# A change to a kernel

A Trainium2 kernel in raw Bass. Each change is traced through the code before it is run; then its result is given, and at the end why.

## The inputs

From the reference program:

~~~python
kernel_name = 'mk_perceiver_d1_seqx_r2_0635d6'
~~~

The reference program's inputs, by name, type and shape:

~~~text
x: float32 [32, 32, 1024]
ctx_512: float32 [32, 257, 256]
L0_xattn_Wq: float32 [1024, 1024]
L0_xattn_Wkv_expand: float32 [2048, 256]
L0_xattn_Wout: float32 [1024, 1024]
L0_attn_nu_log: float32 [128]
L0_attn_theta_log: float32 [128]
L0_attn_B_re: float32 [128, 1024]
L0_attn_B_im: float32 [128, 1024]
L0_attn_C_re: float32 [1024, 128]
L0_attn_C_im: float32 [1024, 128]
L0_attn_D: float32 [1024]
L0_ffn_in_gamma: float32 [1024]
L0_ffn_in_beta: float32 [1024]
L0_ffn_agg_w: float32 [1024, 1024]
L0_ffn_agg_b: float32 [1024]
L0_ffn_pn_gamma: float32 [1024]
L0_ffn_pn_beta: float32 [1024]
L0_ffn_d1_w: float32 [1024, 4096]
L0_ffn_d1_b: float32 [4096]
L0_ffn_d2_w: float32 [4096, 1024]
L0_ffn_d2_b: float32 [1024]
L0_ffn_bc_w: float32 [1024, 1024]
L0_ffn_bc_b: float32 [1024]
L0_ffn_gate_w: float32 [1024, 1024]
L0_ffn_gate_b: float32 [1024]
L0_ffn_out_gamma: float32 [1024]
L0_ffn_out_beta: float32 [1024]
~~~

## The kernel

This version passes the check below. Parts that the changes do not touch are left out, as marked.

~~~python
from contextlib import ExitStack
import concourse.bass as bass
from concourse import mybir
F32 = mybir.dt.float32
I32 = mybir.dt.int32
ALU = mybir.AluOpType
ACT = mybir.ActivationFunctionType
AX = mybir.AxisListType
P = 128
BANK = 512
TWO_PI = 6.283185307179586
MASKED = -1.0e38
# ... lines 13 to 17 left out
    def one(self, instruction, by=1):
# ... lines 19 to 26 left out
def build(nc, x, xT, ctxT_d, wkT_d, wvT_d, wqT_d, woT_d, bT_d, cT_d, nu_log, theta_log, Dskip,
          in_gamma, in_beta, agg_w, agg_b, pn_gamma, pn_beta, d1_w, d1_b, d2_w, d2_b,
          bc_w, bc_b, gate_w, gate_b, out_gamma, out_beta, out):
    NB, SQ, D = x.shape
    L = 256
    HEADS = 16
    HD = D // HEADS
    KD, KL = D // P, L // P
    BT = P // SQ
    G = NB // BT
    TG = G // 2
# ... lines 38 to 43 left out
    assert SQ == 32 and P == NST and L == 2 * P and W4 == 256 and H4 == 2 * BANK and TG * P == BANK
    x_t = x.rearrange("b s d -> (b s) d").rearrange("(g p) d -> g p d", p=P)
    out_t = out.rearrange("b s d -> (b s) d").rearrange("(g p) d -> g p d", p=P)
    with ExitStack() as ctx:
        mem = ctx.enter_context(nc.sbuf_tensor("mem", [P, 53200], F32))
# ... lines 49 to 61 left out
        R_O = R_WKV + KL * 2 * D
        R_WO = R_O + G * D
        R_BC = R_WO + KD * D
# ... lines 65 to 69 left out
        oT = shaped(take(G * D, R_O), g=G, k=KD, t=P)
        xcT = [shaped(take(KD * BANK, R_WO + g * KD * BANK), k=KD, t=BANK) for g in range(2)]
        woT = shaped(take(KD * D, R_WO), k=KD, n=D)
        ctxT = [shaped(take(KL * BANK, R_BC + 2 * D + g * KL * BANK), k=KL, t=BANK) for g in range(2)]
        bT = shaped(take(2 * D, R_BC), c=2, k=KD, n=NST)
        cT = shaped(take(2 * D, R_BC + 2 * D), c=2, n=D)
        gw = shaped(take(KD * D, R_WQ), k=KD, n=D)
        kT = shaped(take(4 * D, R_T), c=KD, t=BANK)
        v = shaped(take(4 * D, R_T + 4 * D), t=TG, n=D)
        R_U = R_T + 8 * D
        top[0] = R_U
        qT = shaped(take(4 * D), c=KD, t=BANK)
        soft = [shaped(take(HEADS * SQ), h=HEADS, k=SQ) for _ in range(2)]
        probsT = shaped(take(HEADS * P), h=HEADS, q=P)
        QUAD, TOK = KD // 2, 2 * P
# ... lines 85 to 89 left out
        lo, hi = slice(0, QUAD), slice(QUAD, KD)
        early, late = slice(0, TOK), slice(TOK, BANK)
        x_sum = [[shaped(take(D, R_U + (4 + i) * D), k=QUAD, t=TOK) for i in range(3)],
# ... lines 93 to 97 left out
        x1 = take(D, R_U + 4 * D)
        x1n = take(D, R_U + 5 * D)
# ... lines 100 to 103 left out
        stmp = shaped(take(2 * P), c=2, b=BT, t=SQ)
        R_H = top[0]
        hT = shaped(take(2 * P), c=2, b=BT, t=SQ)
        R_SKIP = top[0]
        dskip = take(D)
        diag = shaped(take(BANK, R_SKIP), t=TG, n=P)
        q_first, q_u2, q_u3 = take(TOK, R_H - TOK), take(TOK, R_H), take(TOK, R_SKIP + BANK)
        soft.append(shaped(take(HEADS * SQ, R_SKIP), h=HEADS, k=SQ))
# ... lines 112 to 122 left out
        last_product = shaped(take(BANK, R_T + D), w=2, m=2 * BT, t=SQ)
        th_old = take(W4, R_T + D + BANK)
        last_weight = shaped(take(2 * SQ, R_T + D + BANK + W4), w=2, t=SQ)
        h_last = shaped(take(2 * NB, R_T + D + BANK + W4 + 2 * SQ), c=2, b=NB)
        last_sum = shaped(take(4 * BT, R_T + D + BANK + W4 + 2 * SQ + 2 * NB), w=2, c=2, b=BT)
        row_pick = take(2 * NB - BT, R_T + D + BANK + W4 + 2 * SQ + 2 * NB + 4 * BT)
# ... lines 129 to 141 left out
        causal = take(SQ)
# ... lines 143 to 149 left out
        rs8 = take(G)
# ... lines 151 to 187 left out
        x2_d = nc.dram_tensor("x2_spill", [G, P, D], F32, kind="Internal").ap()
        gate_d = nc.dram_tensor("gate_spill", [G, P, D], F32, kind="Internal").ap()
        def bank(i, cols=BANK):
            return ps[:, i * BANK:i * BANK + cols]
        TA, TB = bank(0), bank(1)
# ... lines 193 to 209 left out
        wo_in = sem("wo_in")
        b_in, c_in = sem("b_in"), sem("c_in")
        c_negated = sem("c_negated")
        state_zero = sem("state_zero")
        mean_diag, mean_full, xc_ready = sem("mean_diag"), sem("mean_full"), sem("xc_ready")
        v8_ready, rs_ready = sem("v8_ready"), sem("rs_ready")
        proj_full, proj_evac = sem("proj_full"), sem("proj_evac")
        wq_sums, x_sums = sem("wq_sums"), sem("x_sums")
        q_full, q_read = sem("q_full"), sem("q_read")
# ... lines 219 to 221 left out
        dskip_loaded = sem("dskip_loaded")
# ... lines 223 to 226 left out
        o_full, o_evac = sem("o_full"), sem("o_evac")
        s_full, s_read = sem("s_full"), sem("s_read")
        shifted_ready = sem("shifted_ready")
        exp_ready = sem("exp_ready")
        pT_ready = sem("pT_ready")
        y_full, y_read = sem("y_full"), sem("y_read")
        x1n_ready = sem("x1n_ready")
# ... lines 234 to 267 left out
        passed_dve, passed_pe = sem("passed_dve"), sem("passed_pe")
        out_done = sem("out_done")
        block = ctx.enter_context(nc.Block())
        K0, V0, K1, V1, PROJ = 0, KD, 2 * KD, 3 * KD, 4 * KD
        NP = KD // 2
        P1, P6, P7, P5, P2, P4, P3 = range(1, 8)
        U2, U3, C22, U4, C11, C21, C12 = range(1, 8)
        Q_END = 7 * 2 * NP
# ... lines 276 to 282 stand in the diff
        OLD = G - 2
        FIRST = [8, 42, 66, 96, 123]
        GAPS = [(2, 0, 1)] + [(2, 2, 1)] * (STEPS - 1)
        HID_A, HID_B = 11, 18
        def gates_after(step, q):
            first = FIRST[step] + sum(GAPS[step])
            return first + (q + 1) * (FIRST[step + 1] - first) // PIECES
        def half_done(step, q):
# ... lines 291 to 300 left out
        def _(sp):
            sp.dma_start(ctxT[0], ctxT_d[0]).then_inc(ctx_in[0], 16)
            sp.dma_start(x_all[:, 0:TG, :], x_t[0:TG].rearrange("g p d -> p g d")).then_inc(xs_in[0], 16)
# ... lines 304 to 307 left out
            sp.dma_start(x_all[:, TG:G, :], x_t[TG:G].rearrange("g p d -> p g d")).then_inc(xs_in[1], 16)
# ... lines 309 to 312 left out
            for name, w in (("in_g", in_gamma), ("in_b", in_beta), ("agg_b", agg_b), ("pn_g", pn_gamma),
                            ("pn_b", pn_beta), ("d2_b", d2_b), ("bc_b", bc_b)):
                for j in range(NJ):
                    sp.dma_start(packed[name][32 * j:32 * j + 32, :],
                                 w[None, j * W4:(j + 1) * W4].broadcast_to([32, W4])).then_inc(par_loaded, 16)
            sp.wait_ge(q_full, Q_END)
            sp.dma_start(woT, woT_d).then_inc(wo_in, 16)
            sp.dma_start(bT, bT_d).then_inc(b_in, 16)
            sp.dma_start(gw, gate_w).then_inc(gw_loaded, 16)
            sp.wait_ge(proj_full, PROJ)
            sp.dma_start(cT, cT_d).then_inc(c_in, 16)
            def load_resident(r, signal):
# ... lines 325 to 332 stand in the diff
            sp.dma_start(shaped(ring[0], j=2, n=D), agg_w[0]).then_inc(slot_in[0], 16)
            def store_x2(g):
                sp.wait_ge(c_read, 2 * g + 3)
                sp.dma_start(x2_d[g, :, :], x2).then_inc(x2_stored, 16)
            def next_x(g):
# ... lines 338 to 343 stand in the diff
            for i in range(1, G // 2):
                next_x(2 * i)
                store_x2(2 * i - 2)
                next_x(2 * i + 1)
                store_x2(2 * i - 1)
                sp.wait_ge(y_full, 4 * i)
                load_resident(1 + i, res_o)
            sp.wait_ge(y_full, 2 * G)
# ... lines 352 to 357 left out
            for j in range(NJ):
                sp.dma_start(d1_bias[32 * j:32 * j + 32, :],
                             d1_b[None, j * H4:(j + 1) * H4].broadcast_to([32, H4])).then_inc(dbias_loaded, 16)
# ... lines 361 to 389 left out
            sp.dma_start(t_gamma, out_gamma[None, :].broadcast_to([P, D])).then_inc(tail_in, 16)
            sp.dma_start(t_beta, out_beta[None, :].broadcast_to([P, D])).then_inc(tail_in, 16)
# ... lines 392 to 409 left out
        def _(pool):
# ... lines 411 to 420 left out
            quad = shaped(probsT[:, 0, :], j=BT, k=SQ)
            then(nc.gpsimd.memset(quad, 0.0))
            then(nc.gpsimd.affine_select(out=quad, in_=quad, compare_op=ALU.is_ge, fill=MASKED, base=0,
                                         pattern=[[-SQ, BT], [-1, SQ]], channel_multiplier=1))
# ... lines 425 to 434 left out
            for g in range(2):
                tiles = slice(g * TG, (g + 1) * TG)
                pool.wait_ge(v8_ready, g + 1)
                power_of(rs8[:, tiles], veps8[:, tiles], power8[:, tiles]).then_inc(rs_ready, 1)
# ... lines 439 to 445 left out
            pool.wait_ge(q_full, 7 * NP)
# ... lines 447 to 449 left out
            def residual(g, xd=xd):
                pool.wait_ge(var_ready, g + 1)
                power_of(rstd, veps, power).then_inc(rstd_ready, 1)
                if xd is not xd_last and g:
                    pool.wait_ge(c_read, 2 * g + 1)
                pool.wait_ge(x1n_ready, g + 1)
                nc.gpsimd.tensor_tensor(xd, x1n, dskip, ALU.mult).then_inc(xd_half, 1)
                pool.wait_ge(xd_half, g + 1)
                nc.gpsimd.tensor_tensor(xd, xd, x1, ALU.add).then_inc(xd_ready, 1)
            pool.wait_ge(s_full, G)
# ... lines 460 to 462 left out
            ones_where_zero(row_pick[:, NB - BT:NB], 1 - SQ, [[-SQ, BT]]).then_inc(pick_ready, 1)
            pool.wait_ge(dskip_loaded, 16)
            for g in range(G - 1):
                residual(g)
            pool.wait_ge(zv_ready, 1)
            power_of(zscale[:, 0:OLD], vz[:, 0:OLD], powers8[:, 0:OLD]).then_inc(zr_ready, 1)
            residual(G - 1, xd_last)
# ... lines 470 to 480 left out
            for j in range(NJ):
                then(ones_where_zero(spread.rearrange("p g (q s) -> p g q s", q=BT), -32 * j,
                                     [[-BT, G], [-1, BT], [0, SQ]], 0.5))
# ... lines 484 to 492 left out
        def _(act):
# ... lines 494 to 503 left out
            def projected(p, dst):
                act.wait_ge(proj_full, p + 1)
                copy(dst, bank(p % 3)).then_inc(proj_evac, 1)
            def keys(p):
                if p == K1:
                    act.wait_ge(s_full, TG)
                projected(p, kT[:, p % KD, :])
            def values(p):
                if p == V1:
                    act.wait_ge(o_full, 2 * TG)
                t, n = divmod(p % KD, 2)
                projected(p, v[:, t, n * BANK:(n + 1) * BANK])
            def first_product(p):
                act.wait_ge(q_full, 7 * p + P1)
                if p:
                    act.wait_ge(q_read, 7 * (p - 1) + C11)
                copy(q_first, q_bank(p, P1)).then_inc(first_copied, 1)
            def exponentials(t):
# ... lines 522 to 528 stand in the diff
                    copy(oT[:, t, :, 64 * n:64 * n + 64], shaped(bank(4 + n), k=KD, t=64)).then_inc(o_evac, 1)
            for p in range(K0, V0):
                keys(p)
            for p in range(V0, K1):
                values(p)
            first_product(0)
            act.wait_ge(ssm_in, 32)
            nc.scalar.activation(ssm[:, 2:4], ssm[:, 0:2], ACT.Exp).then_inc(ssm_act, 1)
            first_product(1)
            first_product(2)
            act.wait_ge(ssm_arg, 1)
            nc.scalar.activation(ssm[:, 7:8], ssm[:, 4:5], ACT.Exp)
            nc.scalar.activation(ssm[:, 8:9], ssm[:, 5:6], ACT.Sin)
            nc.scalar.activation(ssm[:, 9:10], ssm[:, 5:6], ACT.Sin, scale=0.5).then_inc(ssm_act, 1)
            nc.scalar.activation(scratch, ssm[:, 0:1], ACT.Exp)
            first_product(3)
# ... lines 545 to 556 stand in the diff
            for p in range(K1, V1):
# ... lines 558 to 575 stand in the diff
                for c in range(2):
                    last = nc.scalar.activation(state[0][:, c, :, 16:16 + SQ],
                                                shaped(bank(6)[:, c * P:(c + 1) * P], b=BT, t=SQ),
                                                ACT.Copy, scale=gam)
                last.then_inc(bu_evac, 1)
            act.wait_ge(gam_ready, 1)
            act.wait_ge(const_ready, 2)
            act.sem_inc(bu_evac, 1)
# ... lines 584 to 586 left out
            last = x2_d.rearrange("g (b s) d -> (g b) s d", s=SQ)
            act.wait_ge(pick_ready, 1)
            act.wait_ge(x2_stored, 16 * OLD)
            for j in range(NJ):
                act.dma_start(th_old[32 * j:32 * j + OLD * BT, :], last[0:OLD * BT, SQ - 1, j * W4:(j + 1) * W4])\
# ... lines 592 to 595 left out
            def z_norm(t):
                act.wait_ge(zx_loaded, 16 * t + 16)
                act.wait_ge(zshift_ready, 1 if t < OLD else 2)
                nc.scalar.activation(zst, zst, ACT.Identity, scale=zscale[:, t:t + 1], bias=zshift[:, t:t + 1])\
                    .then_inc(z_ready, 1)
            def tanh(t, tile):
                act.wait_ge(g_read, 2 * t + 4)
                nc.scalar.activation(tile, tile, ACT.Tanh, scale=0.5).then_inc(tanh_ready, 1)
# ... lines 604 to 622 left out
            act.wait_ge(y_read, 2 * G)
# ... lines 624 to 648 left out
            nc.scalar.activation(t_gamma, t_gamma, ACT.Copy, scale=float(D) ** 0.5).then_inc(gamma_ready, 1)
# ... lines 650 to 658 left out
        def _(dve):
# ... lines 660 to 668 left out
            def norm(dst, src, n):
                dve.wait_ge(rstd_ready, n + 1)
                return nc.vector.tensor_scalar(dst, src, mv[:, 0:1], rstd, ALU.subtract, ALU.mult)
# ... lines 672 to 705 left out
            def tile_stats(t):
                if t % TG == 0:
                    dve.wait_ge(xs_in[t // TG], 16)
# ... lines 709 to 713 left out
            def mean_diagonals(g):
                tiles = slice(g * TG, (g + 1) * TG)
                ts(veps8[:, tiles], mv8[:, tiles, 1], LN_EPS, float(HD), ALU.add, ALU.mult).then_inc(v8_ready, 1)
                if g:
                    dve.wait_ge(mean_full, g)
                for t in range(TG):
                    last = ts(diag[:, t, :], ident, mv8[:, g * TG + t, 0:1], None, ALU.mult)
                last.then_inc(mean_diag, 1)
            def centre(g, ks):
                dve.wait_ge(mean_full, g + 1)
                dve.wait_ge(xT_in[g], 16)
                for k in ks:
                    tt(xcT[g][:, k, :], xcT[g][:, k, :], bank((3, 6)[g]), ALU.subtract).then_inc(xc_ready, 1)
# ... lines 727 to 737 left out
            def x_t1(g):
                dve.wait_ge(xc_ready, KD * (g + 1))
                if g:
                    dve.wait_ge(q_full, 7 * (NP - 1) + P1)
                tt(x_sum[g][0], xcT[g][:, lo, late], xcT[g][:, lo, early], ALU.subtract).then_inc(x_sums, 1)
            def x_t2(g):
                dve.wait_ge(x_sums, 4 * g + 1)
                if g:
                    dve.wait_ge(q_full, 7 * (NP - 1) + P7)
# ... lines 747 to 749 left out
            def x_t4(g):
                dve.wait_ge(x_sums, 4 * g + 2)
                if g:
                    dve.wait_ge(q_full, 7 * (NP - 1) + P2)
                tt(x_sum[g][2], xcT[g][:, hi, early], x_sum[g][1], ALU.subtract).then_inc(x_sums, 1)
            def u2(p):
                dve.wait_ge(first_copied, p + 1)
                dve.wait_ge(q_full, 7 * p + P6)
                if p:
                    dve.wait_ge(q_read, 7 * p)
                tt(q_u2, q_first, q_bank(p, P6), ALU.add).then_inc(q_read, 1)
            def u3(p):
                dve.wait_ge(q_full, 7 * p + P7)
# ... lines 763 to 770 stand in the diff
            def u4(p):
                tt(q_u2, q_u2, q_bank(p, P5), ALU.add).then_inc(q_read, 1)
            def quarter11(p):
                dve.wait_ge(q_full, 7 * p + P2)
                tt(qT[:, p % NP, early], q_first, q_bank(p, P2), ALU.add).then_inc(q_read, 1)
            def quarter21(p):
                dve.wait_ge(q_full, 7 * p + P4)
                tt(qT[:, NP + p % NP, early], q_u3, q_bank(p, P4), ALU.add).then_inc(q_read, 1)
            def quarter12(p):
                dve.wait_ge(q_full, 7 * p + P3)
# ... lines 781 to 788 stand in the diff
                for e in range(2):
                    ins = tt(sc[:, e::2, :], shaped(score_bank(t, e), h=HEADS // 2, k=SQ), mask, ALU.add)
                    chain.one(ins) if e == 0 else ins.then_inc(s_read, 1)
                dve.wait_ge(s_read, t + 1)
                then(nc.vector.reduce_max(mx, sc, axis=AX.X))
# ... lines 794 to 806 stand in the diff
                    dve.wait_ge(o_full, 2 * t)
                for j in range(BT):
                    r = slice(32 * j, 32 * j + 32)
                    last = nc.vector.transpose(probsT[r, :, 32 * j:32 * j + SQ], sc[r].rearrange("p h k -> p (h k)"))
                last.then_inc(pT_ready, 1)
            nc.vector.memset(kT[:, 0, :], 0.0).then_inc(warm_ready, 1)
            dve.wait_ge(const_ready, 1)
            for t in range(TG):
# ... lines 815 to 826 left out
            u2(0)
            tile_stats(6)
            u3(0)
# ... lines 830 to 837 left out
            quarter12(0)
            centre(1, range(4))
            u2(1)
            u3(1)
# ... lines 842 to 848 left out
            quarter12(1)
            angles()
            u2(2)
            u3(2)
# ... lines 853 to 858 left out
            quarter12(2)
            x_t1(1)
            u2(3)
            u3(3)
            x_t2(1)
            quarter22(3)
            u4(3)
            x_t3(1)
            x_t4(1)
            quarter11(3)
# ... lines 869 to 906 stand in the diff
            u4(7)
            quarter11(7)
# ... lines 909 to 922 stand in the diff
                    dve.wait_ge(x_loaded, 16 * g + 16)
                dve.wait_ge(y_full, 2 * g + n + 1)
                tt(x1[:, h], x_in[:, h], bank(2 + n), ALU.add).then_inc(y_read, 1)
                dve.wait_ge(y_read, 2 * g + n + 1)
                settled()
                ins = nc.vector.bn_stats(s6[:, n, :], x1[:, h])
                if n == 0:
                    chain.one(ins)
                    return
                then(ins)
# ... lines 933 to 941 stand in the diff
                now, old = slice(16, 16 + SQ), slice(16 - s, 16 - s + SQ)
                to = dst[:, :, :, now] if l < 4 else hT
                then(stt(stmp.rearrange("p c b t -> p (c b) t"),
                         src.rearrange("p c b t -> p (c b) t")[:, :, old], a,
                         src.rearrange("p c b t -> p (c b) t")[:, :, now], ALU.mult, ALU.add))
                chain.one(stt(to[:, 0], src[:, 1, :, old], nb, stmp[:, 0], ALU.mult, ALU.add))
                ins = stt(to[:, 1], src[:, 0, :, old], b, stmp[:, 1], ALU.mult, ALU.add)
# ... lines 949 to 953 left out
            def last_weights():
                nc.vector.memset(last_weight[:, 0, SQ - 1:SQ], 1.0)
                then(nc.vector.memset(last_weight[:, 1, SQ - 1:SQ], 0.0))
                for l in range(5):
                    s = 2 ** l
                    near, far = slice(SQ - s, SQ), slice(SQ - 2 * s, SQ - s)
# ... lines 960 to 964 left out
            def last_state():
                dve.wait_ge(bu_evac, G + 1)
                u = state[0].rearrange("p c b t -> p (c b) t")[:, :, 16:16 + SQ]
                shape = [P, 2, 2 * BT, SQ]
                then(tt(last_product, u[:, None, :, :].broadcast_to(shape),
                        last_weight[:, :, None, :].broadcast_to(shape), ALU.mult))
                then(nc.vector.reduce_sum(last_sum.rearrange("p w c b -> p (w c b)"),
                                          last_product.rearrange("p w m t -> p (w m) t"), axis=AX.X))
                new = slice(NB - BT, NB)
                tt(h_last[:, 0, new], last_sum[:, 0, 0], last_sum[:, 1, 1], ALU.subtract).then_inc(hl_ready, 1)
                tt(h_last[:, 1, new], last_sum[:, 0, 1], last_sum[:, 1, 0], ALU.add).then_inc(hl_ready, 1)
            def add_half(g, n, xd, at):
                h = slice(n * BANK, (n + 1) * BANK)
                dve.wait_ge(c_full, 2 * g + n + 1)
                tt(x2[:, h], xd[:, h], bank(at + n), ALU.add).then_inc(c_read, 1)
# ... lines 980 to 988 left out
            def add_states(g, first):
                dve.wait_ge(xd_ready, g + 1)
                if not first:
                    dve.wait_ge(x2_stored, 16 * g)
                for n in range(2):
                    add_half(g, n, xd, 4)
                state_stats(g)
            def z_variances(lo, hi):
                dve.wait_ge(dve_chain, chain.n)
                ts(vz[:, lo:hi], mvz[:, lo:hi, 1], LN_EPS, None, ALU.add).then_inc(zv_ready, 1)
            def z_shifts(lo, hi, n):
# ... lines 1000 to 1008 stand in the diff
                dve.wait_ge(xd_ready, g)
                residual(g, 0)
                recurrence(g - 1)
                residual(g, 1)
                if g < G - 1:
                    add_states(g - 1, g == 1)
                if g == OLD:
# ... lines 1016 to 1025 left out
            def row_stats(src, factor, eps):
                then(nc.vector.bn_stats(s6f, src))
                st_n.one(tt(s24, s6f[:, None, :].broadcast_to([P, NJ, 6]),
                            group_mask[:, :, None].broadcast_to([P, NJ, 6]), ALU.mult))
                dve.wait_ge(st_full, st_n.n)
                settled()
                then(nc.vector.bn_aggr(mv, bank(7)[:, 0:24]))
# ... lines 1033 to 1041 left out
            then(tt(th, bank(6)[:, 0:W4], th_old, ALU.add))
# ... lines 1043 to 1047 left out
            then(tt(th, bank(6)[:, 0:W4], packed["agg_b"], ALU.add))
            def gate_sum(t, n):
                h = slice(n * BANK, (n + 1) * BANK)
# ... lines 1051 to 1054 left out
                tt(to[:, h], bank(4 + n), gate_bias[:, h], ALU.add).then_inc(g_read, 1)
            def hidden_sum(step, i):
                h = slice(i * BANK, (i + 1) * BANK)
                dve.wait_ge(slot_used, used_to(step, (i + 1) * KD - 1))
                tt(hid[:, h], bank(2 + i), d1_bias[:, h], ALU.add).then_inc(hsum_ready, 1)
# ... lines 1060 to 1066 left out
            for step in range(STEPS):
# ... lines 1068 to 1090 left out
                then(tt(th, bank(6)[:, 0:W4], thb, ALU.add))
# ... lines 1092 to 1094 left out
            for j in range(NJ):
                r = slice(32 * j, 32 * j + 32)
                last = tt(bcast[r, j, :], bank(6)[r, 0:W4], packed["bc_b"][r, :], ALU.add)
            last.then_inc(bc_ready, 1)
            gate_sum(G - 1, 1)
            def gated(t, n):
                h = slice(n * BANK, (n + 1) * BANK)
# ... lines 1102 to 1104 left out
                stt(gate_back[:, t, h], gate_back[:, t, h], 1.0, bank(2 + 2 * (t % 2) + n), ALU.add, ALU.mult)\
# ... lines 1106 to 1124 left out
            def finish(t):
                dve.wait_ge(rs_done, t + 1)
                dve.wait_ge(c_ready, t + 1)
                for n in range(2):
                    h = slice(n * BANK, (n + 1) * BANK)
                    dve.wait_ge(xb_full, 2 * t + n + 1)
                    stt(x_back[:, t, h], t_c[t % 2][:, h], t_rs[t % 2], bank((0, 6)[t % 2] + n), ALU.mult, ALU.add)\
# ... lines 1132 to 1149 left out
        def _(pe):
            A, B = Count(a_full), Count(b_full)
            def four(fulls, free, dst, blocks):
                if not (isinstance(fulls.term, int) and fulls.term + fulls.n == 0):
                    pe.wait_ge(free, fulls.term + fulls.n)
                for i, b in enumerate(blocks):
                    last = nc.tensor.transpose(dst[:, i * P:(i + 1) * P], b, ident)
                fulls.one(last)
# ... lines 1158 to 1161 left out
            def cols(ap, *ks):
                return [ap[:, k * P:(k + 1) * P] for k in ks]
            def product(dst, lhsTs, rhss):
                for k, (l, r) in enumerate(zip(lhsTs, rhss)):
                    last = nc.tensor.matmul(dst, l, r, start=(k == 0), stop=(k == len(lhsTs) - 1))
                return last
            def free_bank(p):
                if p >= 3:
                    pe.wait_ge(proj_evac, p - 2)
            def keys(p):
                c, g = p % KD, p // K1
# ... lines 1173 to 1177 left out
                product(bank(p % 3), [wkT[:, c // 2, k, (c % 2) * P:(c % 2 + 1) * P] for k in range(KL)],
                        [ctxT[g][:, k, :] for k in range(KL)]).then_inc(proj_full, 1)
            def values(p):
                t, n = divmod(p % KD, 2)
                g = p // V1
                if p == V0:
                    pe.wait_ge(wv_in, 16)
                free_bank(p)
                product(bank(p % 3), [ctxT[g][:, k, t * P:(t + 1) * P] for k in range(KL)],
                        [wvT[:, k, n * BANK:(n + 1) * BANK] for k in range(KL)]).then_inc(proj_full, 1)
            def quarter_product(to, w, xs):
                for k in range(QUAD):
                    last = nc.tensor.matmul(to, w[:, k, :], xs[:, k, :], start=k == 0, stop=k == QUAD - 1)
                last.then_inc(q_full, 1)
            def q1(p):
                c, g = p % NP, p // NP
                if g == 0:
                    pe.wait_ge(wq_in[c], 16)
                if c == 0:
                    pe.wait_ge(xc_ready, KD * g + QUAD)
                pe.wait_ge(q_read, 7 * (p - 1) + U4) if p else pe.wait_ge(proj_evac, K1 - 2)
                quarter_product(q_bank(p, P1), wqT[:, c, lo, 0:P], xcT[g][:, lo, early])
            def q6(p):
                c, g = p % NP, p // NP
                pe.wait_ge(wq_sums, 4 * c + 2)
                pe.wait_ge(x_sums, 4 * g + 2)
                pe.wait_ge(q_read, 7 * (p - 1) + C11) if p else pe.wait_ge(proj_evac, K1 - 1)
                quarter_product(q_bank(p, P6), wq_sum[c][1], x_sum[g][1])
            def q7(p):
                c, g = p % NP, p // NP
                pe.wait_ge(wq_sums, 4 * c + 3)
                pe.wait_ge(x_sums, 4 * g + 3)
                if p:
                    pe.wait_ge(q_read, 7 * (p - 1) + C21)
                quarter_product(q_bank(p, P7), wqT[:, c, lo, P:2 * P], xcT[g][:, lo, late])
            def q5(p):
                c, g = p % NP, p // NP
                pe.wait_ge(q_read, 7 * (p - 1) + C12) if p else pe.wait_ge(proj_evac, K1)
                quarter_product(q_bank(p, P5), wq_sum[c][0], x_sum[g][0])
            def q2(p):
                c, g = p % NP, p // NP
                pe.wait_ge(first_copied, p + 1)
                quarter_product(q_bank(p, P2), wqT[:, c, hi, 0:P], xcT[g][:, hi, early])
            def q4(p):
                c, g = p % NP, p // NP
                pe.wait_ge(x_sums, 4 * g + 4)
                pe.wait_ge(q_read, 7 * p + U2)
                quarter_product(q_bank(p, P4), wqT[:, c, hi, P:2 * P], x_sum[g][2])
            def q3(p):
                c, g = p % NP, p // NP
                pe.wait_ge(wq_sums, 4 * c + 4)
                pe.wait_ge(q_read, 7 * p + U3)
                quarter_product(q_bank(p, P3), wq_sum[c][2], xcT[g][:, hi, late])
            def means(g):
# ... lines 1232 to 1255 stand in the diff
                        for r in range(2):
                            pair = slice(64 * r, 64 * r + 64)
                            last = nc.tensor.matmul(bank(4 + r)[64 * e:64 * e + HD, c * 64:(c + 1) * 64],
                                                    v[pair, t % TG, h * HD:(h + 1) * HD], probsT[pair, h, pair],
                                                    start=True, stop=True)
                            if h == HEADS - 1:
                                last.then_inc(o_full, 1)
            pe.wait_ge(warm_ready, 1)
            for n in (BANK, BANK, BANK // 2):
                nc.tensor.matmul(bank(7, n), kT[:, 0, 0:P], kT[:, 0, 0:n], start=True, stop=True)
            pe.wait_ge(const_ready, 1)
            for p in range(K0, V0):
                keys(p)
            values(V0)
            values(V0 + 1)
            means(0)
            for p in range(V0 + 2, K1):
                values(p)
            def rest(p):
                q5(p)
                q2(p)
                q4(p)
                q3(p)
            q1(0)
            q6(0)
            q7(0)
            rest(0)
            q1(1)
            means(1)
# ... lines 1285 to 1321 stand in the diff
            keys(K1 + 1)
            pe.wait_ge(q_read, 7 * 2 * NP)
# ... lines 1324 to 1349 stand in the diff
                bank_b(*cols(x1n, 4, 5, 6, 7))
            def inputs(g):
                pe.wait_ge(bu_evac, g + 1)
                for c in range(2):
                    for k in range(KD):
                        if c == 0 and k == 0:
                            pe.wait_ge(a_free, A.n)
                        if c == 0 and k == 4:
                            pe.wait_ge(b_free, B.n)
                        last = nc.tensor.matmul(bank(6)[:, c * P:(c + 1) * P], bT[:, c, k, :], x1nT[:, k, :],
                                                start=(k == 0), stop=(k == KD - 1))
                last.then_inc(bu_full, 1)
            def outputs(g, first, at=4):
                pe.wait_ge(h_ready, g + 1)
                for n in range(2):
                    if not first:
# ... lines 1366 to 1382 stand in the diff
            for g in range(2, G):
                transpose_x1n(g - 1)
                project(g, 0)
                inputs(g - 1)
                project(g, 1)
                outputs(g - 1, False)
            transpose_x1n(G - 1)
# ... lines 1390 to 1399 left out
            def gates(count):
                for _ in range(count):
# ... lines 1402 to 1409 left out
                    for j in range(NJ):
                        r = slice(32 * j, 32 * j + 32)
                        last = nc.tensor.matmul(bank(4 + n)[r, :], zT[:, k, r], gw[:, k, n * BANK:(n + 1) * BANK],
                                                start=(k == 0), stop=(k == KD - 1))
                    if k == KD - 1:
                        last.then_inc(g_full, 1)
                    if u == 2 * KD - 1 and t + 1 < G:
                        z_transposes(t + 1)
            def stats(n):
                pe.wait_ge(st_in, n)
                nc.tensor.matmul(bank(7)[:, 0:24], same_row, small[:, 107:131], start=True, stop=True)\
# ... lines 1421 to 1427 left out
            def rows_product(n, chunks):
                for c in range(2):
                    k = 2 * n + c
                    for j in range(NJ):
                        last = nc.tensor.matmul(bank(6)[32 * j:32 * j + 32, 0:W4],
# ... lines 1433 to 1435 left out
                return last
            def last_tokens():
                def rows(j):
                    return bank(6)[32 * j:32 * j + 32, 0:W4]
# ... lines 1440 to 1448 left out
                for c in range(2):
                    for j in range(NJ):
                        last = nc.tensor.matmul(rows(j), h_last[:, c, :], cT[:, c, j * W4:(j + 1) * W4],
                                                start=False, stop=(c == 1))
                last.then_inc(cl_full, 1)
# ... lines 1454 to 1472 left out
            for step in range(STEPS):
# ... lines 1474 to 1481 left out
                for q in range(PIECES):
# ... lines 1483 to 1498 left out
                    if q < D1P:
# ... lines 1500 to 1502 left out
                        for j in range(NJ):
                            last = nc.tensor.matmul(bank(2 + i)[32 * j:32 * j + 32, :],
                                                    tT[:, k % 2, 32 * (k // 2):32 * (k // 2) + 32],
                                                    piece[:, j, :], start=(k == 0), stop=(k == KD - 1))
                    else:
# ... lines 1508 to 1512 left out
                        for jj in range(2):
                            j = 2 * jp + jj
                            for n in range(NJ):
                                last = nc.tensor.matmul(bank(6)[32 * n:32 * n + 32, 0:W4],
# ... lines 1517 to 1519 left out
                    if q not in RESIDENT_Q:
                        used.one(last)
# ... lines 1522 to 1526 left out
            for n in range(AGG):
                pe.wait_ge(bc_in[n], 16)
                last = rows_product(n, shaped(bc_slot[n], j=2, n=D))
            last.then_inc(bc_full, 1)
# ... lines 1531 to 1533 left out
            def broadcast(t):
                for n in range(2):
                    if t >= 2:
                        pe.wait_ge(bb_read, 2 * t - 3 + n)
                    nc.tensor.matmul(bank(2 + 2 * (t % 2) + n), spread[:, t, :],
                                     bcast.rearrange("p j n -> p (j n)")[:, n * BANK:(n + 1) * BANK],
                                     start=True, stop=True).then_inc(bb_full, 1)
            def skipped(t):
                pe.wait_ge(x2_in[t], 16)
                for n in range(2):
                    h = slice(n * BANK, (n + 1) * BANK)
                    if t >= 2:
                        pe.wait_ge(fin_ready, 2 * t - 3 + n)
                    to = bank((0, 6)[t % 2] + n)
# ... lines 1548 to 1601 left out
~~~

## The check

Each version is built for the chip and then run in the instruction-level simulator with its race detector on. The run must end, and the outputs must be finite and agree with the reference within bounds. A version can fail by a data race, a semaphore race, a deadlock, NaN or inf, wrong values, a read of memory that it has not written, or a refusal by the build. The simulator fills memory that was never written with NaN and refuses most reads of bytes that still belong to an earlier tile.

## Change 1, to the kernel above

~~~diff
--- before.py
+++ after.py
@@ -276,7 +276,9 @@
         def q_bank(p, product):
             return bank((1, 2, 3, 0)[(7 * p + product - P1) % 4], TOK)
         def score_bank(t, e):
-            return bank((4 if t == 1 else 6) + e, TOK)
+            if t < TG:
+                return bank(4 + 2 * (t // 2) + e)[:, t % 2 * TOK:(t % 2 + 1) * TOK]
+            return bank((4 if t == TG + 1 else 6) + e, TOK)
         RESIDENT_Q = [2, 4, 5, 8, 9, 12, 14, 16, 18, 20, 22, 24, 27, 29]
         STREAMED_Q = [q for q in range(PIECES) if q not in RESIDENT_Q]
         AGG = KD // 2
@@ -325,8 +327,6 @@
                 sp.dma_start(as_piece(resident[r], RESIDENT_Q[r]), piece_source(RESIDENT_Q[r])).then_inc(signal, 16)
             for r in range(2):
                 load_resident(r, res_wkv)
-            sp.wait_ge(pT_ready, 6)
-            sp.dma_start(dskip, Dskip[None, :].broadcast_to([P, D])).then_inc(dskip_loaded, 16)
             sp.wait_ge(s_full, G)
             sp.dma_start(x_in, x_t[0, :, :]).then_inc(x_loaded, 16)
             sp.dma_start(gate_bias, gate_b[None, :].broadcast_to([P, D])).then_inc(gbias_loaded, 16)
@@ -338,6 +338,8 @@
                 sp.wait_ge(y_read, 2 * g)
                 sp.dma_start(x_in, x_t[g, :, :]).then_inc(x_loaded, 16)
             next_x(1)
+            sp.wait_ge(pT_ready, G)
+            sp.dma_start(dskip, Dskip[None, :].broadcast_to([P, D])).then_inc(dskip_loaded, 16)
             sp.wait_ge(o_full, 2 * G)
             for m in (1, 2):
                 sp.dma_start(shaped(ring[m], j=2, n=D), agg_w[m]).then_inc(slot_in[m], 16)
@@ -522,7 +524,7 @@
                 act.wait_ge(shifted_ready, t + 1)
                 if t % TG == 0:
                     act.wait_ge(rs_ready, t // TG + 1)
-                nc.scalar.activation(soft[t % 3], soft[t % 3], ACT.Exp, scale=rs8[:, t:t + 1]).then_inc(exp_ready, 1)
+                nc.scalar.activation(soft[(t + 1) % 3], soft[(t + 1) % 3], ACT.Exp, scale=rs8[:, t:t + 1]).then_inc(exp_ready, 1)
             def attended(t):
                 for n in range(2):
                     act.wait_ge(o_full, 2 * t + n + 1)
@@ -545,12 +547,12 @@
             first_product(4)
             exponentials(0)
             exponentials(1)
-            exponentials(2)
             first_product(5)
             attended(0)
             attended(1)
+            exponentials(2)
+            first_product(6)
             exponentials(3)
-            first_product(6)
             attended(2)
             first_product(7)
             attended(3)
@@ -558,18 +560,16 @@
                 keys(p)
             values(V1)
             values(V1 + 1)
-            exponentials(TG)
-            values(V1 + 2)
-            values(V1 + 3)
-            exponentials(TG + 1)
-            values(V1 + 4)
-            values(V1 + 5)
-            exponentials(TG + 2)
-            attended(TG)
+            exponentials(4)
+            for p in range(V1 + 2, V1 + 6):
+                values(p)
+            exponentials(5)
             values(V1 + 6)
             values(V1 + 7)
-            exponentials(TG + 3)
-            for t in range(TG + 1, G):
+            exponentials(6)
+            attended(4)
+            exponentials(7)
+            for t in range(5, G):
                 attended(t)
             def bu(g):
                 act.wait_ge(bu_full, g + 1)
@@ -763,8 +763,6 @@
                 dve.wait_ge(q_read, 7 * p + U2)
                 tt(q_u3, q_u2, q_bank(p, P7), ALU.add).then_inc(q_read, 1)
             def quarter22(p):
-                if p == NP:
-                    dve.wait_ge(s_full, TG)
                 dve.wait_ge(q_full, 7 * p + P5)
                 dve.wait_ge(q_read, 7 * p + U3)
                 tt(qT[:, NP + p % NP, late], q_u3, q_bank(p, P5), ALU.add).then_inc(q_read, 1)
@@ -781,8 +779,8 @@
                 dve.wait_ge(q_read, 7 * p + U4)
                 tt(qT[:, p % NP, late], q_u2, q_bank(p, P3), ALU.add).then_inc(q_read, 1)
             def shifted(t):
-                dve.wait_ge(s_full, t + 1)
-                sc = soft[t % 3]
+                dve.wait_ge(s_full, t + 2 - t % 2 if t < TG else t + 1)
+                sc = soft[(t + 1) % 3]
                 if t >= 3:
                     dve.wait_ge(pT_ready, t - 2)
                 mask = causal[:, None, :].broadcast_to([P, HEADS // 2, SQ])
@@ -794,13 +792,13 @@
                 tt(sc, sc, mx[:, :, None].broadcast_to([P, HEADS, SQ]), ALU.subtract)\
                     .then_inc(shifted_ready, 1)
             def weights(t):
-                sc = soft[t % 3]
+                sc = soft[(t + 1) % 3]
                 dve.wait_ge(exp_ready, t + 1)
                 then(nc.vector.reduce_sum(rs, sc, axis=AX.X))
                 then(nc.vector.reciprocal(ri, rs))
                 then(tt(sc, sc, ri[:, :, None].broadcast_to([P, HEADS, SQ]), ALU.mult))
             def turned_weights(t):
-                sc = soft[t % 3]
+                sc = soft[(t + 1) % 3]
                 if t == 0:
                     dve.wait_ge(probs_zero, 1)
                 if t:
@@ -869,38 +867,38 @@
             quarter21(3)
             quarter12(3)
             u2(4)
+            u3(4)
             shifted(0)
-            u3(4)
-            shifted(1)
-            shifted(2)
-            weights(0)
             quarter22(4)
             u4(4)
+            shifted(1)
             quarter11(4)
-            turned_weights(0)
+            weights(0)
             quarter21(4)
             quarter12(4)
+            turned_weights(0)
+            u2(5)
+            u3(5)
             weights(1)
-            u2(5)
-            turned_weights(1)
-            u3(5)
-            shifted(3)
             quarter22(5)
             u4(5)
+            turned_weights(1)
             quarter11(5)
+            shifted(2)
             quarter21(5)
+            quarter12(5)
+            shifted(3)
             weights(2)
-            quarter12(5)
-            turned_weights(2)
             u2(6)
             u3(6)
-            weights(3)
+            turned_weights(2)
             quarter22(6)
             u4(6)
-            turned_weights(3)
             quarter11(6)
             quarter21(6)
+            weights(3)
             quarter12(6)
+            turned_weights(3)
             u2(7)
             u3(7)
             quarter22(7)
@@ -909,14 +907,6 @@
             quarter21(7)
             quarter12(7)
             powers()
-            shifted(TG)
-            for t in range(TG, G):
-                if t + 1 < G:
-                    shifted(t + 1)
-                weights(t)
-                turned_weights(t)
-            dve.wait_ge(c_in, 16)
-            nc.vector.tensor_scalar_mul(cT[:, 1, :], cT[:, 1, :], -1.0).then_inc(c_negated, 1)
             def residual(g, n):
                 h = slice(n * BANK, (n + 1) * BANK)
                 if n == 0:
@@ -933,9 +923,8 @@
                 settled()
                 then(nc.vector.bn_aggr(mv, s6))
                 nc.vector.tensor_scalar_add(veps, mv[:, 1:2], LN_EPS).then_inc(var_ready, 1)
-                if g == 0:
-                    dve.wait_ge(o_full, 2 * G)
-                norm(x1n, x1, g).then_inc(x1n_ready, 1)
+                if g:
+                    norm(x1n, x1, g).then_inc(x1n_ready, 1)
             def level(l):
                 s, src, dst = 2 ** l, state[l % 2], state[(l + 1) % 2]
                 a, b, nb = (apow[:, l, i:i + 1] for i in range(3))
@@ -1000,9 +989,25 @@
                 dve.wait_ge(zr_ready, n)
                 then(tt(zshift[:, lo:hi], mvz[:, lo:hi, 0], zscale[:, lo:hi], ALU.mult))
                 ts(zshift[:, lo:hi], zshift[:, lo:hi], -1.0, None, ALU.mult).then_inc(zshift_ready, 1)
+            shifted(4)
+            weights(4)
+            turned_weights(4)
+            shifted(5)
+            weights(5)
+            shifted(6)
+            turned_weights(5)
+            weights(6)
+            shifted(7)
+            residual(0, 0)
+            weights(7)
+            turned_weights(6)
+            residual(0, 1)
+            turned_weights(7)
+            dve.wait_ge(c_in, 16)
+            nc.vector.tensor_scalar_mul(cT[:, 1, :], cT[:, 1, :], -1.0).then_inc(c_negated, 1)
             dve.sem_inc(c_read, 1)
-            residual(0, 0)
-            residual(0, 1)
+            dve.wait_ge(o_full, 2 * G)
+            norm(x1n, x1, 0).then_inc(x1n_ready, 1)
             last_weights()
             for g in range(1, G):
                 bank_b(x1nT[:, 4:8, :])
@@ -1232,24 +1237,28 @@
                 pe.wait_ge(mean_diag, g + 1)
                 nc.tensor.matmul(bank((3, 6)[g]), ones, diag.rearrange("p t n -> p (t n)"), start=True, stop=True)\
                     .then_inc(mean_full, 1)
-            def score(t):
-                pe.wait_ge(q_read, 7 * NP * (t // TG + 1))
-                pe.wait_ge(proj_evac, V0 if t < TG else V1)
-                if t >= 2:
-                    pe.wait_ge(s_read, 1 if t == 2 else t)
-                m = (t % TG) * P
-                for c in range(KD):
+            def score(t, cs=range(KD)):
+                for c in cs:
+                    pe.wait_ge(q_read, 7 * (NP * (t // TG) + c % NP + 1))
+                    if t >= TG:
+                        pe.wait_ge(proj_evac, K1 + c + 1)
                     for e in range(2):
                         for j in range(BT):
-                            r, q = slice(64 * e, 64 * e + HD), slice(m + 32 * j, m + 32 * j + SQ)
+                            r, q = slice(64 * e, 64 * e + HD), slice(t % TG * P + 32 * j, t % TG * P + 32 * j + SQ)
                             last = nc.tensor.matmul(score_bank(t, e)[32 * j:32 * j + SQ, c * SQ:(c + 1) * SQ],
                                                     qT[r, c, q], kT[r, c, q], start=True, stop=True)
-                last.then_inc(s_full, 1)
+                    if c == KD - 1:
+                        last.then_inc(s_full, 1)
+            def score_all(c):
+                for t in range(TG):
+                    score(t, [c])
             def weighted(t):
                 pe.wait_ge(pT_ready, t + 1)
                 pe.wait_ge(proj_evac, (V0 if t < TG else V1) + 2 * (t % TG) + 2)
                 if t:
                     pe.wait_ge(o_evac, 2 * t)
+                if t == TG:
+                    pe.wait_ge(s_read, TG + 2)
                 for c in range(KD):
                     for e in range(2):
                         h = 2 * c + e
@@ -1285,37 +1294,69 @@
             q6(1)
             q7(1)
             rest(1)
-            for p in (2, 3):
-                q1(p)
-                q6(p)
-                q7(p)
-                rest(p)
+            pe.wait_ge(xc_ready, 2 * KD)
+            q1(2)
+            score_all(0)
+            q6(2)
+            q7(2)
+            q5(2)
+            score_all(4)
+            q2(2)
+            q4(2)
+            score_all(1)
+            q3(2)
+            q1(3)
+            score_all(5)
+            q6(3)
+            q7(3)
+            score_all(2)
+            q5(3)
+            q2(3)
+            score_all(6)
+            q4(3)
+            q3(3)
             q1(4)
+            score_all(3)
             q6(4)
-            score(0)
-            score(1)
             q7(4)
-            q5(4)
-            score(2)
-            q2(4)
-            score(3)
-            q4(4)
-            q3(4)
+            score_all(7)
+            rest(4)
             q1(5)
             q6(5)
-            weighted(0)
             q7(5)
             q5(5)
+            weighted(0)
             q2(5)
-            weighted(1)
             q4(5)
             q3(5)
-            for p in (6, 7):
-                q1(p)
-                q6(p)
-                q7(p)
-                weighted(p - 4)
-                rest(p)
+            weighted(1)
+            q1(6)
+            q6(6)
+            q7(6)
+            q5(6)
+            q2(6)
+            q4(6)
+            weighted(2)
+            q3(6)
+            q1(7)
+            q6(7)
+            q7(7)
+            q5(7)
+            weighted(3)
+            q2(7)
+            q4(7)
+            q3(7)
+            def project(g, n, ks=range(KD)):
+                if n == 0 and ks[0] == 0:
+                    pe.wait_ge(o_evac, 2 * g + 2)
+                if g and ks[0] == 0:
+                    pe.wait_ge(y_read, 2 * g - 1 + n)
+                for k in ks:
+                    last = nc.tensor.matmul(bank(2 + n), oT[:, g, k, :], woT[:, k, n * BANK:(n + 1) * BANK],
+                                            start=(k == 0), stop=(k == KD - 1))
+                if ks[-1] == KD - 1:
+                    last.then_inc(y_full, 1)
+            first, second = range(KD // 2), range(KD // 2, KD)
             pe.wait_ge(q_read, 7 * (2 * NP - 1) + U4)
             keys(K1)
             pe.wait_ge(q_read, 7 * (2 * NP - 1) + C11)
@@ -1324,26 +1365,33 @@
             for p in range(K1 + 2, V1):
                 keys(p)
             values(V1)
+            pe.wait_ge(s_read, TG)
             score(4)
-            values(V1 + 1)
-            values(V1 + 2)
+            for p in range(V1 + 1, V1 + 4):
+                values(p)
+            pe.wait_ge(o_evac, 2 * TG)
             score(5)
-            values(V1 + 3)
-            values(V1 + 4)
+            for p in range(V1 + 4, V1 + 7):
+                values(p)
+            pe.wait_ge(s_read, TG + 1)
             score(6)
-            values(V1 + 5)
+            values(V1 + 7)
+            pe.wait_ge(wo_in, 16)
+            pe.wait_ge(proj_evac, PROJ - 2)
+            project(0, 0, first)
+            weighted(4)
+            project(0, 0, second)
+            pe.wait_ge(s_read, TG + 3)
             score(7)
-            weighted(4)
-            values(V1 + 6)
-            values(V1 + 7)
+            project(0, 1, first)
             weighted(5)
-            def project(g, n):
-                if n == 0:
-                    pe.wait_ge(o_evac, 2 * g + 2)
-                if g:
-                    pe.wait_ge(y_read, 2 * g - 1 + n)
-                product(bank(2 + n), [oT[:, g, k, :] for k in range(KD)],
-                        [woT[:, k, n * BANK:(n + 1) * BANK] for k in range(KD)]).then_inc(y_full, 1)
+            project(0, 1, second)
+            project(1, 0, first)
+            weighted(6)
+            project(1, 0, second)
+            project(1, 1, first)
+            weighted(7)
+            project(1, 1, second)
             def transpose_x1n(g):
                 pe.wait_ge(x1n_ready, g + 1)
                 bank_a(*cols(x1n, 0, 1, 2, 3))
@@ -1366,17 +1414,10 @@
                         pe.wait_ge(c_read, 2 * g + n)
                     product(bank(at + n), [hT[:, c].rearrange("p b t -> p (b t)") for c in range(2)],
                             [cT[:, c, n * BANK:(n + 1) * BANK] for c in range(2)]).then_inc(c_full, 1)
-            pe.wait_ge(wo_in, 16)
             pe.wait_ge(b_in, 16)
             pe.wait_ge(proj_evac, PROJ)
-            project(0, 0)
-            weighted(6)
-            project(0, 1)
-            weighted(7)
-            project(1, 0)
             transpose_x1n(0)
             inputs(0)
-            project(1, 1)
             pe.wait_ge(c_negated, 1)
             pe.wait_ge(o_evac, 2 * G)
             outputs(0, True)
~~~

### Trace

1. The diff, hunk by hunk.
- `score_bank`: t=0,1 share banks 4,5 in halves; t=2,3 share banks 6,7; t=5 uses 4,5; t=4,6,7 use 6,7.
- SP: the dskip load moves behind `next_x(1)` and waits `pT_ready` G=8.
- ACT: `soft[(t+1)%3]`, with a new order of exponentials, values and attended.
- DVE: the `s_full` wait leaves `quarter22`; `shifted` gets new waits; the softmax order changes; `residual(0,·)` moves in between the late tiles; `norm` of tile 0 is split off.
- PE: `score` takes chunks, `score_all` is new, an `xc_ready` wait comes before `q1(2)`, `project` runs in halves among `weighted`, and the old `project` calls go.

2. Constants: D=1024, KD=8, NP=4, TG=4, G=8, K1=16, V1=24, PROJ=32, HD=64.

3. Are the shared score banks safe? `shifted(0)` and `shifted(1)` both wait `s_full` 2, and `shifted(2)` and `shifted(3)` wait 4. `s_full` rises only at c=7, and `score_all(7)` is the last chunk call. The Trainium skill says matmuls complete in program order, so DVE reads a bank only after both of its halves are written. For a fixed e, rows 64e onward go to one bank, so two row tiles never share one. Every score matmul is a single start/stop product, so bits cleared by a neighbour destroy no partial sum.

4. Bank 6 holds group 1's mean. `score_all(0)` writes it for t=2 behind `pe.wait_ge(xc_ready, 2 * KD)`, after all eight `centre(1)` reads. Could that wait deadlock? `centre(1, range(4))` stands before `u2(1)`. The other four chunks lie in left-out lines, either 842-848 or 853-858. Placed after `u2(2)` they would deadlock, because `u2(2)` needs `q1(2)`. The printed lines do not decide this.

5. Does q data exist for each chunk? `pe.wait_ge(q_read, 7 * (NP * (t // TG) + c % NP + 1))` needs 7 for c=0 and 4, 14 for c=1 and 5, 28 for c=3 and 7. Product p writes qT chunks p and p+4, so the counts match. `score_all(3)` follows `q3(3)` and `q1(4)`, so 28 is reachable. kT of group 0 is covered by the earlier `proj_evac` wait K1-2 in `q1(0)`.

6. Removed wait: `quarter22(4)` overwrites qT chunk 4, late half. It waits for `q5(4)`, which is in `rest(4)` after `score_all(7)`. In-order matmul completion therefore covers every group 0 score. Later quarters come after it.

7. Soft buffers: t=0..7 use 1,2,0,1,2,0,1,2. ACT and the three DVE functions agree. soft[2] shares R_SKIP with diag, whose reader `means(1)` finished before `centre(1)`. soft[0] and soft[1] lie over `x_sum[0][0]`, last read by `q5(3)`, for which `quarter22(3)` waited. The last user of soft[2] is t=7, so dskip must wait for `pT_ready` 8, and it does.

8. Early run: `shifted(1)` precedes `turned_weights(0)`, so `weighted(0)` on banks 4,5 follows both reads through `pT_ready` 1. ACT: exponentials(1) needs `shifted(1)`, and then `first_product(5)` frees `u2(5)`. `attended(1)` needs `weighted(1)`, which needs pT 2 and o_evac 2; `turned_weights(1)` needs o_full 2 from `weighted(0)`. exponentials(2) follows `attended(1)`, and DVE reaches `weights(2)` after `quarter12(5)`, which needs only `q3(5)`, issued before `weighted(1)`. `weighted(3)` waits o_evac 6 from `attended(2)`, issued before `first_product(7)`. No cycle appears.

9. Late run: `score(4)` takes 6,7 after s_read 4; `score(5)` takes 4,5 after o_evac 8; `score(6)` after s_read 5; `score(7)` after s_read 7. `weighted(4)` waits s_read 6, so the bank 4,5 scores of t=5 have been read. ACT's values 26-29 before exponentials(5) need PE's 28 and 29, which come after `score(5)` and need only `proj_evac` 26 and 27. `attended(4)` needs `weighted(4)`, which needs pT 5, given by `turned_weights(4)` before `shifted(5)`.

10. Projection: `project(0,0)` uses bank 2, last held by p=29; `proj_evac` PROJ-2=30 covers it. Bank 3 is free after the q products. Interleaved `weighted` and `score` start flags clear other banks only, so the split sums in banks 2 and 3 survive. `project(1,0)` waits y_read 1 and `project(1,1)` waits 2.

11. Does that y_read arrive? `residual(0,0)` needs x_in, loaded after `s_full` 8, and y_full 1; PE passes both before `project(1,0)`. `turned_weights(6)` needs o_full 12 from `weighted(5)`, also earlier. `residual(0,1)` needs y_full 2, before `project(1,0,first)`. Then `weighted(6)`, `turned_weights(7)` (o_full 14) and `weighted(7)` follow. `next_x(1)` gets y_read 2, dskip gets pT 8, Pool passes `dskip_loaded`, and `rstd_ready` lets `norm` go. The chain ends.

12. Does x1 land on live softmax data? x1 at R_U+4D lies over soft[0] (first half) and soft[1] (second half). `residual(0,0)` follows `turned_weights(5)`, the last reader of soft[0], with the chained steps of `weights(6)` and `shifted(7)` between them. `residual(0,1)` follows `turned_weights(6)`, the last reader of soft[1], directly. Its only wait, y_full 2, is met before pT 7, so no semaphore covers this write after read. Both are DVE instructions on a strict FIFO, and the Trainium skill's Vector page says the next operation starts only when the pipeline has emptied; its stale cases are reads after writes. The values are therefore right, though a detector that demands a wait for same-engine write-after-read would object. `u2` does carry such a wait, `q_read` 7*p, which keeps the doubt open.

13. x1n overlays probsT. `norm(x1n, x1, 0)` comes after `dve.wait_ge(o_full, 2 * G)`, so every `weighted` has read it. `transpose_x1n(0)` writes banks 0,1 after `proj_evac` PROJ. `inputs(0)` takes bank 6 after `x1n_ready`, hence after `shifted(7)`. `outputs(0)` on 4,5 waits o_evac 16. `c_negated` is produced before `norm`, so PE's wait ends.

14. Weighing: no printed line yields a certain fault. The riskiest new access is `residual(0,1)` over soft[1], closed by DVE's in-order queue rather than by a semaphore. A data race report there is the main alternative, and a deadlock at the `xc_ready` wait is next. The forecast is that the version will pass.

Verdict before the run: it passes the check (chance of passing: 66 in 100).

### Result

The version failed with a data race.

~~~text
RaceCondition: Single-core race (core 0)
WRITE(mem) without proper synchronization with prior op READ(mem) which is DVE instruction #257, but this WRITE is only synchronized with DVE instructions through #256.
Prior Instruction I-1452 : DVE StreamTranspose wait:S[o_full]>=12 out=[dt.float32@mem_set+46080:[[53200, 32], [128, 16], [1, 32]]] in=[dt.float32@mem_set+45568:[[53200, 32], [1, 512]]] 
Current Instruction I-1457 : DVE TensorTensor wait:S[y_full]>=2 out=[dt.float32@mem_set+45568:[[53200, 128], [1, 512]]] in=[dt.float32@mem_set+41472:[[53200, 128], [1, 512]], dt.float32@ps_set+1536:[[4096, 128], [1, 512]]] op=AluOpType.add  update:S[y_read]++1
~~~

## Trying a fix

Step 12 names this fault: `residual(0, 1)` writes x1's second half over `soft[1]` (45568), after DVE transpose #257 of `turned_weights(6)` (`o_full` 12) read it. The add waits only for `y_full` 2, synchronized through #256, so it needs `pT_ready` 7. Chained waits in `weights(6)` already cover `residual(0, 0)`.

~~~diff
--- before.py
+++ after.py
@@ -1002,4 +1002,5 @@
             weights(7)
             turned_weights(6)
+            dve.wait_ge(pT_ready, TG + 3)
             residual(0, 1)
             turned_weights(7)
~~~

`turned_weights(6)` raises `pT_ready` to 7 on its last transpose, so the new wait covers all four reads before x1 is written. It cannot deadlock, because that increment comes earlier on the same engine and its own `o_full` 12 is reachable. The eighth increment follows the wait. What remains is a second race that this report hid, in the split norm, the later dskip load or left-out overlays; a pass is more likely. Chance of passing: 77 in 100.

The patched version passed the check.

The run confirms that the order behind `dve.wait_ge(pT_ready, TG + 3)` was the one missing; the patched version was not run on a chip. The patch cures the fault with a real completion wait. It keeps the whole change. That `weights(6)` covers `residual(0, 0)` rests on the left-out helper `then`; the detector accepted that pair.

## Why change 1 failed

The message shows the rule at work: even between two DVE instructions, a write over bytes read earlier needs a wait or an explicit drain covering the read.

In the passing kernel `turned_weights(G-1)` came before both residual halves. The wait `dve.wait_ge(y_read, 2 * g + n + 1)` inside `residual(0, 0)` followed all transposes and covered them. The change puts `turned_weights(6)` between the halves.

On a chip, the Vector page's held model has the add wait for all earlier Vector instructions: its output starts in quadrant 0, the last transpose's in quadrant 3. By that model only the checker objects; not run on a chip.

The trace in hindsight. Step 12 found the exact pair but did not settle it: the forecast assumed that the detector accepts queue order for a same-engine write after read. The step itself cited `u2`, whose `q_read` wait at 7*p guards `q_u2` against DVE's own `quarter12` read: printed evidence that such pairs get a wait. Comparing the old order of `residual(0, 0)` and the transposes with the new one would have shown the lost cover.

Step 12 also quoted the pipeline drain without its limits: the page says it is no data-visibility fence, and that an instruction that is not held starts earlier. The held rule, which does apply here, was not used. Step 14 called the access closed by the queue, named a data race there as the main alternative, and forecast a pass all the same.

The second suspicion, a deadlock at the `xc_ready` wait, is not borne out: the patched version keeps that wait and ran to the end.

To carry over. When instructions of one engine are reordered so that a read of an overlaid buffer moves behind the last wait on that engine's own completions, check that a wait covers the read before the overwrite. For this race detector queue order alone does not count between DVE instructions.
